# A change to a kernel

A Trainium2 kernel in Tile. Each change is traced through the code before it is run; then its result is given, and at the end why.

## The inputs

The reference program's inputs, by name, type and shape:

~~~text
x: float32 [1, 4096, 512]
ctx_1024: float32 [1, 3202, 512]
itok_BxS2_4_31999: int32 [1, 3202]
ctxb_2048x64: float32 [1, 3202, 64]
L0_xattn_A: float32 [64, 64]
L0_xattn_Bmat: float32 [512, 64]
L0_xattn_Cmat: float32 [64, 512]
L0_xattn_W_in: float32 [512, 512]
L0_xattn_b_in: float32 [512]
L0_xattn_W_qkv: float32 [1536, 512]
L0_xattn_b_qkv: float32 [1536]
L0_xattn_W_o: float32 [512, 512]
L0_xattn_b_o: float32 [512]
L0_xattn_W_prog: float32 [512, 64]
L0_xattn_b_prog: float32 [512]
L0_xattn_g1: float32 [512]
L0_xattn_beta1: float32 [512]
L0_xattn_g2: float32 [512]
L0_xattn_beta2: float32 [512]
~~~

## The kernel

This version passes the check below. Parts that the changes do not touch are left out, as marked.

~~~python
from contextlib import ExitStack
import concourse.bass as bass
import concourse.tile as tile
from concourse import mybir
from concourse.masks import make_identity
from concourse._compat import with_exitstack
F32 = mybir.dt.float32
BF16 = mybir.dt.bfloat16
I32 = mybir.dt.int32
AF = mybir.ActivationFunctionType
ALU = mybir.AluOpType
AX = mybir.AxisListType
PSUM = bass.MemoryType.PSUM
DRAM = bass.MemoryType.DRAM
T, S2, H, NH, HD, NS = 4096, 3202, 512, 8, 64, 64
P = 128
NC = H // P
NCH = 26
CK = 124
NDC = NCH // 2
GC = 4
QB = 512
NQB = T // QB
NT = QB // P
QU = QB // 2
LAG = 3
EPS = 1e-5
L = 16
WARM = 8
NCK = T // L // 2
TOL = 2.0**-21
def keys(c):
    return CK if c < GC else CK - 1
def key0(c):
    return c * (CK - 1) + min(c, GC)
# ... lines 36 to 58 left out
):
    nc = tc.nc
    dram = ctx.enter_context(tc.tile_pool(name="dram", bufs=1, space=DRAM))
    x1d = dram.tile([T, H], F32, name="x1d")
    kd = dram.tile([NC, NDC, P, 2 * CK], F32, name="kd")
    vd = dram.tile([NC, NDC, CK, 2, P], F32, name="vd")
    const = ctx.enter_context(tc.tile_pool(name="const", bufs=1))
    u = const.tile([P, L, NCK], F32, name="u")
    ident = const.tile([P, P], F32, name="ident")
    make_identity(nc, ident)
    ones = const.tile([P, HD], F32, name="ones")
    nc.vector.memset(ones, 1.0)
    neg_half = const.tile([P, 1], F32, name="neg_half")
    nc.gpsimd.memset(neg_half, -0.5)
    g1s = const.tile([P, NC], F32, name="g1s")
    be1s = const.tile([P, NC], F32, name="be1s")
    g2s = const.tile([P, NC], F32, name="g2s")
    be2s = const.tile([P, NC], F32, name="be2s")
    bqkv = const.tile([P, 3 * NC], F32, name="bqkv")
    wc = const.tile([P, NC, NS], F32, name="wc")
    bu = const.tile([P, 1], F32, name="bu")
    rowb = const.tile([P, H], F32, name="rowb")
    modb = const.tile([P, H], F32, name="modb")
    a_t = const.tile([P, P], F32, name="a_t")
    nc.vector.memset(a_t, 0.0)
    actx = ctx.enter_context(ExitStack())
    kv = actx.enter_context(tc.tile_pool(name="kv", bufs=1))
    wq = kv.tile([P, NC, H], F32, name="wq")
    wo = kv.tile([P, NC, H], F32, name="wo")
    ln = actx.enter_context(tc.tile_pool(name="ln", bufs=2))
    def normalize(xt, n, name, later=False, pool=None):
        pool = pool or ln
        st = pool.tile([P, nc.vector.BN_STATS_DIM], F32, tag="st", name=f"st_{name}")
        nc.vector.bn_stats(st[:n], xt[:n])
        mv = pool.tile([P, nc.vector.BN_AGGR_DIM], F32, tag="mv", name=f"mv_{name}")
        nc.vector.bn_aggr(mv[:n], st[:n])
        ve = pool.tile([P, 1], F32, tag="ve", name=f"ve_{name}")
        nc.gpsimd.tensor_scalar(ve[:n], mv[:n, 1:2], EPS, None, ALU.add)
        rstd = pool.tile([P, 1], F32, tag="rstd", name=f"rstd_{name}")
        nc.gpsimd.tensor_tensor(rstd[:n], ve[:n], neg_half[:n], ALU.pow)
        nmr = pool.tile([P, 1], F32, tag="nmr", name=f"nmr_{name}")
        nc.gpsimd.tensor_scalar(
            nmr[:n], mv[:n, 0:1], rstd[:n], -1.0, ALU.mult, ALU.mult
        )
        def scaled():
            xh = pool.tile([P, H], F32, tag="xh", name=f"xh_{name}")
            nc.scalar.activation(
                xh[:n], xt[:n], AF.Identity, bias=nmr[:n], scale=rstd[:n]
            )
            return xh
        return scaled if later else scaled()
    def transposes(pool, tag, xh, n, name):
        tp = pool.tile([P, NC, P], F32, tag=tag, name=f"tp_{name}")
        for c in range(NC):
            nc.tensor.transpose(
                tp[:, c, :n], xh[:n, c * P : (c + 1) * P], ident[:n, :n]
            )
        return tp[:, :, :n]
    xp_ = actx.enter_context(tc.tile_pool(name="xp", bufs=2))
    xnp = actx.enter_context(tc.tile_pool(name="xnp", bufs=2))
    qp = actx.enter_context(tc.tile_pool(name="qp", bufs=6))
    ps_m = actx.enter_context(tc.tile_pool(name="ps_m", bufs=2, space=PSUM))
    qt = {}
    def queries(Q, fetched=None):
        xns = []
        for half in range(2):
            xn = xnp.tile([P, NC, QU], F32, tag="xn", name=f"xn_{Q}_{half}")
            xns.append(xn)
            for t in range(NT // 2):
                r = Q * QB + half * QU + t * P
                if fetched:
                    xt = fetched[:, half * (NT // 2) + t, :]
                else:
                    xt = xp_.tile([P, H], F32, tag="x", name=f"x_{r}", bufs=3)
                    nc.sync.dma_start(xt, x[r : r + P, :])
                    yield False
                scaled = normalize(xt, P, f"x{r}", later=True)
                yield False
                yield False
                xh = scaled()
                yield False
                tp = transposes(ps_m, "m", xh, P, f"x{r}")
                yield True
                nc.scalar.copy(xn[:, :, t * P : (t + 1) * P], tp)
                yield False
                yield False
        for hp in range(NC):
            pq = ps_m.tile([P, 512], F32, tag="m", name=f"pq_{Q}_{hp}")
            for half in range(2):
                for i in range(NC):
                    nc.tensor.matmul(
                        pq[:, half * QU : (half + 1) * QU],
                        wq[:, i, hp * P : (hp + 1) * P],
                        xns[half][:, i, :],
                        start=(i == 0),
                        stop=(i == NC - 1),
                    )
            yield True
            t = qp.tile([P, QB], F32, tag="q", name=f"q_{Q}_{hp}")
            nc.scalar.activation(
                t, pq, AF.Identity, bias=bias[:, hp : hp + 1], scale=HD**-0.5
            )
            qt[Q, hp] = t
            yield False
    prep = ExitStack()
    kps = prep.enter_context(tc.tile_pool(name="kps", bufs=2, space=PSUM))
    wp = prep.enter_context(tc.tile_pool(name="wkv", bufs=1))
    cin = prep.enter_context(tc.tile_pool(name="cin", bufs=3))
    ctp = prep.enter_context(tc.tile_pool(name="cT", bufs=2))
    wsrc = wqkv_t.rearrange("(c p) o -> p c o", p=P)
    bias = const.tile([P, 3 * NC], F32, name="bias")
    wk = wp.tile([P, NC, H], F32, name="wk")
    wv = wp.tile([P, NC, H], F32, name="wv")
    raw = [wp.tile([P, NC, H], F32, name=f"raw_{k}") for k in "qkv"]
    def fetch_w(k, queue, part=slice(0, NC)):
        queue.dma_start(raw[k][:, part], wsrc[:, part, k * H : (k + 1) * H])
    def gain(k, w):
        for i in range(NC):
            nc.vector.tensor_scalar(
                w[:, i, :], raw[k][:, i, :], g1s[:, i : i + 1], None, ALU.mult
            )
    def shift(k):
        pr = ps_m.tile([P, 512], F32, tag="m", name=f"pr_{k}")
        for i in range(NC):
            nc.tensor.matmul(
                pr[0:1, :], be1s[:, i : i + 1], raw[k][:, i, :],
                start=(i == 0), stop=(i == NC - 1),
            )
        yield
        row = wp.tile([1, H], F32, name=f"shift_{k}")
        nc.vector.tensor_copy(row, pr[0:1, :])
        yield
        pb = ps_m.tile([P, 512], F32, tag="m", name=f"pb_{k}")
        for o in range(NC):
            nc.tensor.matmul(
                pb[:, o : o + 1], row[:, o * P : (o + 1) * P], ones[0:1, 0:1],
                start=True, stop=True,
            )
        yield
        nc.vector.tensor_tensor(
            bias[:, k * NC : (k + 1) * NC],
            pb[:, :NC],
            bqkv[:, k * NC : (k + 1) * NC],
            ALU.add,
        )
        yield
    def side():
        fetch_w(0, nc.scalar)
        yield from shift(2)
        win = wp.tile([P, NC, H], F32, name="win")
        nc.scalar.dma_start(win, w_in.rearrange("(c p) i -> p c i", p=P))
        bm = wp.tile([P, NC, NS], F32, name="bm")
        nc.scalar.dma_start(bm, bmat.rearrange("(c p) s -> p c s", p=P))
        bi = wp.tile([P, NC], F32, name="bi")
# ... lines 213 to 215 left out
        cb = wp.tile([P, S2 // P, NS], F32, name="cb")
        a = S2 // P * P
        nc.scalar.dma_start(cb, ctxb[:a, :].rearrange("(p c) d -> p c d", p=P))
        cb2 = wp.tile([S2 - a, NS], F32, name="cb2")
        nc.scalar.dma_start(cb2, ctxb[a:, :])
        x0 = wp.tile([P, NT, H], F32, name="x0")
# ... lines 222 to 225 left out
        wp_t = wp.tile([NS, H], F32, name="wp_t")
        nc.scalar.dma_start(wp_t, wprog_t)
        for k in (0, NS):
            nc.scalar.dma_start(a_t[k : k + NS, k : k + NS], at)
        yield
        nc.scalar.dma_start(wo, wo_t.rearrange("(c p) o -> p c o", p=P))
        pw = ps_m.tile([P, 512], F32, tag="m", name="pw")
        for c in range(NC):
            nc.tensor.matmul(
                pw[:NS, :], bm[:, c, :], win[:, c, :], start=(c == 0), stop=(c == NC - 1)
            )
        yield
        wct = wp.tile([NS, H], F32, name="wct")
        nc.vector.tensor_copy(wct, pw[:NS, :])
        yield
        pt = ps_m.tile([P, NC, P], F32, tag="m", name="pt")
        for i in range(NC):
            nc.tensor.transpose(
                pt[:, i, :NS], wct[:, i * P : (i + 1) * P], ident[:NS, :NS]
            )
        yield
        wcr = wp.tile([P, NC, NS], F32, name="wcr")
# ... lines 248 to 253 left out
        pb = ps_m.tile([P, 512], F32, tag="m", name="pb")
        for c in range(NC):
            nc.tensor.matmul(
                pb[:NS, 0:1], bm[:, c, :], bi[:, c : c + 1], start=(c == 0), stop=False
            )
# ... lines 259 to 265 left out
        sums = wp.tile([P, NS], F32, name="sums")
        nc.vector.tensor_reduce(sums, cb.rearrange("p c d -> p d c"), AX.X, ALU.add)
        nc.scalar.dma_start(x0, x[:QB, :].rearrange("(t p) h -> p t h", p=P))
        yield
        pm = ps_m.tile([P, 512], F32, tag="m", name="pm")
        for i, t in enumerate((sums, cb2)):
            n = t.shape[0]
            nc.tensor.matmul(
                pm[:NS, 0:1], t, ones[:n, 0:1], start=(i == 0), stop=(i == 1)
            )
        yield
        mean = wp.tile([NS, 1], F32, name="mean")
        nc.vector.tensor_scalar(mean, pm[:NS, 0:1], 1.0 / S2, None, ALU.mult)
        yield
        for dst, terms in (
            (modb, [(mean, wp_t)]),
            (rowb, [(bias[:, 2 * NC + c : 2 * NC + c + 1], wo[:, c, :]) for c in range(NC)]),
        ):
            pr = ps_m.tile([P, 512], F32, tag="m", name="pr")
            for i, (left, right) in enumerate(terms):
                nc.tensor.matmul(
                    pr, left.to_broadcast([left.shape[0], P]), right,
                    start=(i == 0), stop=(i == len(terms) - 1),
# ... lines 289 to 294 left out
    def load_chunk(c):
        if c < NCH:
            n = keys(c)
            xt = cin.tile([CK, H], F32, tag="cx", name=f"cx_{c}", bufs=8)
            nc.sync.dma_start(xt[:n], ctx_in[key0(c) : key0(c) + n, :])
            cxs[c] = xt
    def norm_chunk(c):
        if c < NCH:
            xhs[c] = normalize(cxs.pop(c), keys(c), f"c{c}", pool=cin)
    def turn_chunk(c):
        if c < NCH:
            g, n = c // GC, keys(c)
            if c % GC == 0:
                cts[g] = ctp.tile([P, NC, GC * CK], F32, tag="ct", name=f"ct_{g}")
            o = key0(c) - key0(g * GC)
            copy = nc.vector.tensor_copy if c % 2 else nc.scalar.copy
            copy(cts[g][:, :, o : o + n], transposes(kps, "t", xhs.pop(c), n, f"c{c}"))
    with tc.manual_schedule():
# ... lines 313 to 331 left out
        first = shift(1)
        for c in range(NCH):
# ... lines 334 to 337 left out
            pv = kps.tile([P, 512], F32, tag="v", name=f"pv_{c}")
# ... lines 339 to 347 left out
            vs = cin.tile([CK, NC, P], F32, tag="vs", name=f"vs_{c}")
# ... lines 349 to 362 left out
            for hp in range(NC):
                pk = kps.tile([P, 512], F32, tag="k", name=f"pk_{g}_{hp}")
# ... lines 365 to 372 left out
                ks = cin.tile([P, GC * CK], F32, tag="ks", name=f"ks_{g}_{hp}")
# ... lines 374 to 384 left out
    lctx = ExitStack()
    ps_s = lctx.enter_context(tc.tile_pool(name="ps_s", bufs=2, space=PSUM))
    ps_b = lctx.enter_context(tc.tile_pool(name="ps_b", bufs=1, space=PSUM))
    ps_o = lctx.enter_context(tc.tile_pool(name="ps_o", bufs=1, space=PSUM))
    accp = actx.enter_context(tc.tile_pool(name="accp", bufs=2))
    op = actx.enter_context(tc.tile_pool(name="op", bufs=6))
    small = actx.enter_context(tc.tile_pool(name="small", bufs=2))
    kp = lctx.enter_context(tc.tile_pool(name="kp", bufs=NDC))
    sp_ = lctx.enter_context(tc.tile_pool(name="sp_", bufs=NDC + LAG + 4))
    o_t = {}
    def scores(w, c):
        n, q = keys(2 * c), w["q"]
        s = ps_s.tile([P, 2, 2, QU], F32, tag="s", name=f"s_{w['name']}_{c}")
        for b in range(2):
            for a in range(2):
                r = slice(a * HD, (a + 1) * HD)
                nc.tensor.matmul(
                    s[:n, a, b, :],
                    kts[(*w["at"][:2], c)][r, b * n : (b + 1) * n],
                    q[r],
                    start=True,
                    stop=True,
                )
        t = sp_.tile([CK, 2, 2, QU], F32, tag="s", name=f"p_{w['name']}_{c}")
        w["s"][c] = t
        w["ps"] = s
        nc.scalar.copy(t[:n], s[:n])
    def running(w, c):
        n, s = keys(2 * c), w["ps"]
        if c == 0:
            w["top"] = w["s"][0]
            return
        before = w["top"]
        if c == 1:
            w["top"] = accp.tile([CK, 2, 2, QU], F32, tag="top", name=f"top_{w['name']}")
        nc.vector.tensor_tensor(w["top"][:n], s[:n], before[:n], ALU.max)
    def maximum(w):
        m = small.tile([P, 2, 2], F32, tag="m", name=f"m_{w['name']}")
        tps = []
        for t in range(2):
            tp = ps_m.tile([P, 2, 2, CK], F32, tag="m", name=f"tt_{w['name']}_{t}")
            tps.append(tp)
            for a in range(2):
                for b in range(2):
                    nc.tensor.transpose(
                        tp[:, a, b, :],
                        w["top"][:, a, b, t * P : (t + 1) * P],
                        ident[:CK, :CK],
                    )
        yield
        for t in range(2):
            nc.vector.tensor_reduce(
                m[:, t, :], tps[t].rearrange("p a b k -> p a (b k)"), AX.X, ALU.max
            )
        yield
        mb = ps_b.tile([P, 2, QU], F32, tag="b", name=f"mb_{w['name']}")
        w["mb"] = mb
        for t in range(2):
            for a in range(2):
                nc.tensor.transpose(
                    mb[:CK, a, t * P : (t + 1) * P],
                    m[:, t, a : a + 1].to_broadcast([P, CK]),
                    ident,
                )
    def subtract(w, c):
        n, t = keys(2 * c), w["s"][c]
        nc.vector.tensor_tensor(
            t[:n],
            t[:n],
            w["mb"][:n].unsqueeze(2).to_broadcast([n, 2, 2, QU]),
            ALU.subtract,
        )
    def weights(w, c):
        n, t = keys(2 * c), w["s"][c]
        nc.scalar.activation(t[:n], t[:n], AF.Exp)
        if w["last"] and c in PE_SUMS:
            return
        before = w.get("acc")
        if before is None:
            w["acc"] = t
            return
        if c == 1:
            w["acc"] = accp.tile([CK, 2, 2, QU], F32, tag="acc", name=f"acc_{w['name']}")
        nc.gpsimd.tensor_tensor(w["acc"][:n], t[:n], before[:n], ALU.add)
    def product(w, c):
        n, t = keys(2 * c), w["s"].pop(c)
        if c == 0:
            w["po"] = ps_o.tile([P, 2, QU], F32, tag="o", name=f"po_{w['name']}")
        for b in range(2):
            for a in range(2):
                nc.tensor.matmul(
                    w["po"][a * HD : (a + 1) * HD, 0, :],
                    vts[(*w["at"][:2], c)][:n, b, a * HD : (a + 1) * HD],
                    t[:n, a, b, :],
                    start=(c == 0 and b == 0),
                    stop=(c == NDC - 1 and b == 1),
                )
        if w["last"] and c in PE_SUMS:
            if c == PE_SUMS[0]:
                w["pd"] = ps_m.tile([P, 512], F32, tag="m", name=f"pd_{w['name']}")
            sums(w["pd"], t, n, c == PE_SUMS[0], False)
    def sums(pd, t, n, start, stop):
        for b in range(2):
            for a in range(2):
                nc.tensor.matmul(
                    pd[a * HD : (a + 1) * HD, :QU],
                    ones[:n],
                    t[:n, a, b, :],
                    start=(start and b == 0),
                    stop=(stop and b == 1),
                )
    def finish_last(w):
        Q, hp, half = w["at"]
        o = o_t[Q, hp][:, half * QU : (half + 1) * QU]
        nc.scalar.copy(o, w["po"][:, 0, :])
        sums(w["pd"], w["acc"], CK, False, True)
        rd = op.tile([P, QU], F32, tag="rd", name="rd_last", bufs=1)
        for t in range(2):
            nc.vector.reciprocal(
                rd[:, t * P : (t + 1) * P], w["pd"][:, t * P : (t + 1) * P]
            )
        nc.vector.tensor_tensor(o, o, rd, ALU.mult)
    def finish(w):
        Q, hp, half = w["at"]
        name = w["name"]
        if half == 0:
            o_t[Q, hp] = op.tile([P, QB], F32, tag="o", name=f"o_{Q}_{hp}")
        o = o_t[Q, hp][:, half * QU : (half + 1) * QU]
        nc.scalar.copy(o, w["po"][:, 0, :])
        acc = w["acc"]
        both = accp.tile([CK, 2, QU], F32, tag="both", name=f"both_{name}", bufs=1)
        nc.gpsimd.tensor_tensor(both, acc[:, :, 0, :], acc[:, :, 1, :], ALU.add)
        yield False
        yield False
        pd = ps_m.tile([P, 2, 2, CK], F32, tag="m", name=f"pd_{name}")
        for t in range(2):
            for a in range(2):
                nc.tensor.transpose(
                    pd[:, t, a, :], both[:, a, t * P : (t + 1) * P], ident[:CK, :CK]
                )
        yield True
        rd = small.tile([P, 2, 2], F32, tag="rd", name=f"rd_{name}")
        nc.vector.tensor_reduce(rd, pd, AX.X, ALU.add)
        nc.vector.reciprocal(rd, rd)
        wide = op.tile([P, 2, 2, HD], F32, tag="rd", name=f"wide_{name}", bufs=1)
        nc.scalar.copy(wide, rd.unsqueeze(3).to_broadcast([P, 2, 2, HD]))
        yield False
        yield False
        rb = ps_m.tile([P, 512], F32, tag="m", name=f"rb_{name}")
        for t in range(2):
            nc.tensor.transpose(
                rb[:, t * P : (t + 1) * P],
                wide[:, t].rearrange("p a d -> p (a d)"),
                ident,
            )
        yield True
        nc.vector.tensor_tensor(o, o, rb[:, :QU], ALU.mult)
        yield False
    def project(Q, tiles=range(NT), pools=None):
        xp, n_x, n_t = pools or (xp_, 3, 1)
        for t in tiles:
            r = Q * QB + t * P
            xt = xp.tile([P, H], F32, tag="x", name=f"xr_{r}", bufs=n_x)
            nc.sync.dma_start(xt, x[r : r + P, :])
            yield False
            nc.gpsimd.tensor_tensor(xt, xt, rowb, ALU.add)
            pa = ps_m.tile([P, H], F32, tag="m", name=f"pa_{r}")
            for c in range(NC):
                nc.tensor.matmul(
                    pa,
                    o_t[Q, c][:, t * P : (t + 1) * P],
                    wo[:, c, :],
                    start=(c == 0),
                    stop=(c == NC - 1),
                )
            yield True
            x1 = xp.tile([P, H], F32, tag="x1", name=f"x1_{r}")
            nc.vector.tensor_tensor(x1, pa, xt, ALU.add)
            scaled = normalize(x1, P, f"y{r}", later=True)
            xs = x1
            if Q == NQB - 1:
                nc.gpsimd.tensor_tensor(xt, x1, modb, ALU.add)
                xs = xt
            yield False
            yield False
            yield False
            xh = scaled()
            yield False
            nc.sync.dma_start(x1d[r : r + P, :], xs)
            tp = transposes(ps_m, "m", xh, P, f"y{r}")
            yield True
            xn = xp.tile([P, NC, P], F32, tag="xn2", name=f"xn2_{r}", bufs=n_t)
            nc.scalar.copy(xn, tp)
            yield False
            yield False
            half, c0 = divmod(r // L, NCK)
            hs = slice(half * NS, (half + 1) * NS)
            pu = ps_m.tile([P, P], F32, tag="m", name=f"pu_{r}")
            for c in range(NC):
                nc.tensor.matmul(
                    pu[hs], wc[:, c, :], xn[:, c, :], start=(c == 0), stop=(c == NC - 1)
                )
            yield True
            nc.vector.tensor_scalar(
                u[hs, :, c0 : c0 + P // L].rearrange("s j c -> s c j"),
                pu[hs].rearrange("s (c j) -> s c j", j=L),
                bu[hs],
                None,
                ALU.add,
            )
            yield False
    kts, vts = {}, {}
    def load_k(i, c):
        Q, hp, half = units[i]
        if half == 0:
            t = kp.tile([P, 2 * CK], F32, tag="k", name=f"k_{Q}_{hp}_{c}")
            n = 2 * keys(2 * c)
            nc.sync.dma_start(t[:, :n], kd[hp, c, :, :n])
            kts[Q, hp, c] = t
    def load_v(i, c):
        Q, hp, half = units[i]
        if half == 0:
            t = kp.tile([CK, 2, P], F32, tag="v", name=f"v_{Q}_{hp}_{c}")
            n = keys(2 * c)
            nc.sync.dma_start(t[:n], vd[hp, c, :n])
            vts[Q, hp, c] = t
    units = [(Q, hp, half) for Q in range(NQB) for hp in range(NC) for half in range(2)]
    steps = [(i, c) for i in range(len(units)) for c in range(NDC)]
    AHEAD = 4
    PE_SUMS = range(2, NDC, 2)
    ws, first, rest = {}, [], []
    held = {}
    def at(k):
        if 0 <= k < len(steps):
            return ws[steps[k][0]], steps[k][1]
    def background(more=True):
        for k, g in enumerate((first, rest)):
            for again in range(2):
                if not g or not (more or held.get(k)):
                    break
                was = held.get(k)
                held[k] = next(g[0], None)
                if held[k] is None:
                    g.pop(0)
                    continue
                if not was:
                    break
    with tc.manual_schedule():
        for g in range(AHEAD):
            load_k(*steps[g])
        for g in range(len(steps) + NDC + LAG + 2):
# ... lines 636 to 640 left out
            if g < len(steps):
                i, c = steps[g]
                Q, hp, half = units[i]
                if c == 0:
                    ws[i] = dict(
                        name=f"{Q}_{hp}_{half}", at=units[i], s={}, last=i == len(units) - 1,
                        q=qt[Q, hp][:, half * QU : (half + 1) * QU],
                    )
                    if (hp, half) == (1, 1) and Q + 1 < NQB:
                        rest.append(queries(Q + 1))
            now, prev, sub, exp, mul = at(g), at(g - 1), at(b), at(b - 1), at(b - 2)
            ends = {k: at(g - k)[0] for k in (1, 2, 3) if at(g - k) and at(g - k)[1] == NDC - 1}
            if 3 in ends and sub:
                subtract(*sub)
            if prev:
                running(*prev)
            if exp:
                weights(*exp)
            if now:
                scores(*now)
            if 3 not in ends and sub:
                subtract(*sub)
            if 2 in ends:
                next(ends[2]["max"])
            if mul:
                product(*mul)
                if mul[0]["last"] and mul[1] == NDC - 1:
                    finish_last(mul[0])
                elif mul[1] == NDC - 1:
                    first.append(finish(mul[0]))
                    if mul[0]["at"][1:] == (NC - 1, 1):
                        rest.insert(0, project(mul[0]["at"][0]))
            if 3 in ends:
                next(ends[3]["max"], None)
            background(more=1 not in ends)
            if 1 in ends:
                ends[1]["max"] = maximum(ends[1])
                next(ends[1]["max"])
        while first or rest:
            background()
    lctx.close()
    tp_ = ctx.enter_context(tc.tile_pool(name="tp_", bufs=1))
    x1r = x1d.rearrange("(v c j) o -> v j c o", v=2, j=L)
# ... lines 684 to 686 left out
    def fetch(v, j, c0, c1, name):
        if (v, j) not in rows or c0 == 0:
            rows[v, j] = tp_.tile([P, H], F32, tag="row", name=f"row_{name}_{v}_{j}", bufs=2 * L)
        t = rows[v, j][c0:c1]
        nc.sync.dma_start(t, x1r[v, j, c0:c1])
        if c0 == 0:
            nc.gpsimd.tensor_tensor(t, t, modb[:c1], ALU.add)
    tails = [project(NQB - 1, (t,), (tp_, NT, NT)) for t in range(NT)]
    for g in tails:
        next(g)
    for j in range(L):
        fetch(0, j, 0, NCK, "c")
        fetch(1, j, 0, done, "c")
    while tails:
        for g in list(tails):
            if next(g, None) is None:
                tails.remove(g)
    for j in range(L):
        fetch(1, j, done, NCK, "c")
    sp = tp_
    c2 = sp.tile([P, H], F32, name="c2")
    for k in (0, NS):
        nc.scalar.dma_start(c2[k : k + NS], cmat)
    a_half = sp.tile([P, P], F32, name="a_half")
    nc.vector.tensor_scalar(a_half, a_t, 0.5, None, ALU.mult)
    thp = ctx.enter_context(tc.tile_pool(name="thp", bufs=2))
    ps_z = ctx.enter_context(tc.tile_pool(name="ps_z", bufs=3, space=PSUM))
    ps_y = ctx.enter_context(tc.tile_pool(name="ps_y", bufs=3, space=PSUM))
    us = sp.tile([P, NCK], F32, name="us")
# ... lines 716 to 718 left out
    he = [sp.tile([P, NCK], F32, name=f"he{i}") for i in range(2)]
    h = sp.tile([P, L, NCK], F32, name="h")
    ok = sp.tile([P, NCK], F32, name="ok")
    def move(dst, t):
        nc.vector.tensor_copy(dst[:, 1:], t[:, : NCK - 1])
        nc.vector.tensor_copy(dst[NS:, 0:1], t[:NS, NCK - 1 :])
    def sweep(first, start, name, each=None):
        banks = {}
        for j in range(first, L):
            q = j // 4
            if q not in banks:
                z = ps_z.tile([P, 4, NCK], F32, tag="z", name=f"z_{name}_{q}")
# ... lines 731 to 747 left out
            th = thp.tile([P, NCK], F32, tag="th", name=f"th_{name}_{j}")
# ... lines 749 to 752 left out
    def output(j, name):
        s = thp.tile([P, NCK], F32, tag="st", name=f"st_{name}_{j}")
        nc.vector.scalar_tensor_tensor(s, h[:, j, :], 0.5, u[:, j, :], ALU.mult, ALU.add)
        pys = []
        for v in range(2):
            r = slice(v * NS, (v + 1) * NS)
            py = ps_y.tile([P, H], F32, tag="y", name=f"py_{name}_{j}_{v}")
            pys.append(py)
            nc.tensor.matmul(py, s[r], c2[r], start=True, stop=True)
        for v, py in enumerate(pys):
# ... lines 763 to 772 left out
    top = sp.tile([P, 1], F32, name="top")
# ... lines 774 to 777 left out
    df = sp.tile([P, NCK], F32, name="df")
# ... lines 779 to 784 left out
    bad = sp.tile([P, 1], F32, name="bad")
    nc.vector.tensor_reduce(bad, ok, AX.X, ALU.add, negate=True)
    nc.vector.tensor_scalar(bad, bad, float(NCK), None, ALU.add)
    pbad = ps_y.tile([P, H], F32, tag="y", name="pbad")
    nc.tensor.matmul(pbad[0:1, 0:1], bad, ones[:, 0:1], start=True, stop=True)
    nbad = sp.tile([1, 1], I32, name="nbad")
# ... lines 791 to 801 left out
def _columns(a):
    return a.reshape(-1, P).T
_L = "L0_xattn_"
_INS = [
# ... lines 806 to 824 left out
def kernel(**inputs):
# ... lines 826 to 832 left out
    for name, lay in _INS:
# ... lines 834 to 836 left out
        args.append(
            nc.dram_tensor(
# ... lines 839 to 841 left out
    args.append(nc.dram_tensor("out_dram", (T, H), F32, kind="ExternalOutput").ap())
# ... lines 843 to 847 left out
~~~

## The check

Each version is built for the chip and then run in the instruction-level simulator with its race detector on. The run must end, and the outputs must be finite and agree with the reference within bounds. A version can fail by a data race, a semaphore race, a deadlock, NaN or inf, wrong values, a read of memory that it has not written, or a refusal by the build. The simulator fills memory that was never written with NaN and refuses most reads of bytes that still belong to an earlier tile. Tile gives a tile its slot at its first write; tiles of one tag take their slots in the order in which the code first writes them, while other ready work may be reordered; a deadlock over slots is found when the kernel is built.

## Change 1, to the kernel above

~~~diff
--- before.py
+++ after.py
@@ -85,7 +85,7 @@
     kv = actx.enter_context(tc.tile_pool(name="kv", bufs=1))
     wq = kv.tile([P, NC, H], F32, name="wq")
     wo = kv.tile([P, NC, H], F32, name="wo")
-    ln = actx.enter_context(tc.tile_pool(name="ln", bufs=2))
+    ln = actx.enter_context(tc.tile_pool(name="ln", bufs=3))
     def normalize(xt, n, name, later=False, pool=None):
         pool = pool or ln
         st = pool.tile([P, nc.vector.BN_STATS_DIM], F32, tag="st", name=f"st_{name}")
@@ -107,6 +107,28 @@
             )
             return xh
         return scaled if later else scaled()
+    def normalized(xt, name, got):
+        xh = ln.tile([P, H], F32, tag="xh", name=f"xh_{name}")
+        total = ln.tile([P, 1], F32, tag="total", name=f"total_{name}")
+        nc.scalar.activation(xh, xt, AF.Identity, accum_out=total)
+        yield "head"
+        mean = ln.tile([P, 1], F32, tag="mean", name=f"mean_{name}")
+        nc.gpsimd.tensor_scalar(mean, total, -1.0 / H, None, ALU.mult)
+        yield "head"
+        yield "head"
+        square = ln.tile([P, 1], F32, tag="square", name=f"square_{name}")
+        nc.scalar.activation(xh, xt, AF.Square, bias=mean, accum_out=square)
+        yield "head"
+        ve = ln.tile([P, 1], F32, tag="ve", name=f"ve_{name}")
+        nc.gpsimd.tensor_scalar(ve, square, 1.0 / H, EPS, ALU.mult, ALU.add)
+        rstd = ln.tile([P, 1], F32, tag="rstd", name=f"rstd_{name}")
+        nc.gpsimd.tensor_tensor(rstd, ve, neg_half, ALU.pow)
+        nmr = ln.tile([P, 1], F32, tag="nmr", name=f"nmr_{name}")
+        nc.gpsimd.tensor_tensor(nmr, mean, rstd, ALU.mult)
+        yield "head"
+        yield "head"
+        nc.scalar.activation(xh, xt, AF.Identity, bias=nmr, scale=rstd)
+        got.append(xh)
     def transposes(pool, tag, xh, n, name):
         tp = pool.tile([P, NC, P], F32, tag=tag, name=f"tp_{name}")
         for c in range(NC):
@@ -115,51 +137,57 @@
             )
         return tp[:, :, :n]
     xp_ = actx.enter_context(tc.tile_pool(name="xp", bufs=2))
-    xnp = actx.enter_context(tc.tile_pool(name="xnp", bufs=2))
+    xnp = actx.enter_context(tc.tile_pool(name="xnp", bufs=1))
     qp = actx.enter_context(tc.tile_pool(name="qp", bufs=6))
-    ps_m = actx.enter_context(tc.tile_pool(name="ps_m", bufs=2, space=PSUM))
+    ps_m = actx.enter_context(tc.tile_pool(name="ps_m", bufs=1, space=PSUM))
+    ps_f = actx.enter_context(tc.tile_pool(name="ps_f", bufs=1, space=PSUM))
+    turns = [ps_m, ps_f]
+    def bank(name, shape=(P, 512)):
+        turns.reverse()
+        return turns[0].tile(list(shape), F32, tag="m", name=name)
     qt = {}
     def queries(Q, fetched=None):
-        xns = []
-        for half in range(2):
-            xn = xnp.tile([P, NC, QU], F32, tag="xn", name=f"xn_{Q}_{half}")
-            xns.append(xn)
-            for t in range(NT // 2):
-                r = Q * QB + half * QU + t * P
-                if fetched:
-                    xt = fetched[:, half * (NT // 2) + t, :]
-                else:
-                    xt = xp_.tile([P, H], F32, tag="x", name=f"x_{r}", bufs=3)
-                    nc.sync.dma_start(xt, x[r : r + P, :])
-                    yield False
-                scaled = normalize(xt, P, f"x{r}", later=True)
-                yield False
-                yield False
-                xh = scaled()
-                yield False
-                tp = transposes(ps_m, "m", xh, P, f"x{r}")
-                yield True
-                nc.scalar.copy(xn[:, :, t * P : (t + 1) * P], tp)
-                yield False
-                yield False
+        xn = xnp.tile([P, NC, QB], F32, tag="xn", name=f"xn_{Q}")
+        def load(t):
+            r = Q * QB + t * P
+            xt = xp_.tile([P, H], F32, tag="x", name=f"x_{r}", bufs=3)
+            nc.sync.dma_start(xt, x[r : r + P, :])
+            return xt
+        for t in range(NT):
+            name = f"x{Q}_{t}"
+            if fetched:
+                xh = normalize(fetched[:, t, :], P, name)
+                yield "pe"
+                tp = transposes(turns[t % 2], "m", xh, P, name)
+            else:
+                xt, got = load(t), []
+                yield "head"
+                yield "head"
+                yield from normalized(xt, name, got)
+                yield "pe"
+                tp = transposes(ps_m, "m", got[0], P, name)
+            yield "head"
+            nc.scalar.copy(xn[:, :, t * P : (t + 1) * P], tp)
         for hp in range(NC):
-            pq = ps_m.tile([P, 512], F32, tag="m", name=f"pq_{Q}_{hp}")
-            for half in range(2):
-                for i in range(NC):
-                    nc.tensor.matmul(
-                        pq[:, half * QU : (half + 1) * QU],
-                        wq[:, i, hp * P : (hp + 1) * P],
-                        xns[half][:, i, :],
-                        start=(i == 0),
-                        stop=(i == NC - 1),
-                    )
-            yield True
+            name = f"pq_{Q}_{hp}"
+            yield "pe"
+            pq = bank(name) if fetched else ps_m.tile([P, 512], F32, tag="m", name=name)
+            for i in range(NC):
+                nc.tensor.matmul(
+                    pq,
+                    wq[:, i, hp * P : (hp + 1) * P],
+                    xn[:, i, :],
+                    start=(i == 0),
+                    stop=(i == NC - 1),
+                )
+                if i < NC - 1 and not fetched:
+                    yield "pe"
+            yield "head"
             t = qp.tile([P, QB], F32, tag="q", name=f"q_{Q}_{hp}")
             nc.scalar.activation(
                 t, pq, AF.Identity, bias=bias[:, hp : hp + 1], scale=HD**-0.5
             )
             qt[Q, hp] = t
-            yield False
     prep = ExitStack()
     kps = prep.enter_context(tc.tile_pool(name="kps", bufs=2, space=PSUM))
     wp = prep.enter_context(tc.tile_pool(name="wkv", bufs=1))
@@ -178,7 +206,7 @@
                 w[:, i, :], raw[k][:, i, :], g1s[:, i : i + 1], None, ALU.mult
             )
     def shift(k):
-        pr = ps_m.tile([P, 512], F32, tag="m", name=f"pr_{k}")
+        pr = bank(f"pr_{k}")
         for i in range(NC):
             nc.tensor.matmul(
                 pr[0:1, :], be1s[:, i : i + 1], raw[k][:, i, :],
@@ -188,7 +216,7 @@
         row = wp.tile([1, H], F32, name=f"shift_{k}")
         nc.vector.tensor_copy(row, pr[0:1, :])
         yield
-        pb = ps_m.tile([P, 512], F32, tag="m", name=f"pb_{k}")
+        pb = bank(f"pb_{k}")
         for o in range(NC):
             nc.tensor.matmul(
                 pb[:, o : o + 1], row[:, o * P : (o + 1) * P], ones[0:1, 0:1],
@@ -229,7 +257,7 @@
             nc.scalar.dma_start(a_t[k : k + NS, k : k + NS], at)
         yield
         nc.scalar.dma_start(wo, wo_t.rearrange("(c p) o -> p c o", p=P))
-        pw = ps_m.tile([P, 512], F32, tag="m", name="pw")
+        pw = bank("pw")
         for c in range(NC):
             nc.tensor.matmul(
                 pw[:NS, :], bm[:, c, :], win[:, c, :], start=(c == 0), stop=(c == NC - 1)
@@ -238,7 +266,7 @@
         wct = wp.tile([NS, H], F32, name="wct")
         nc.vector.tensor_copy(wct, pw[:NS, :])
         yield
-        pt = ps_m.tile([P, NC, P], F32, tag="m", name="pt")
+        pt = bank("pt", (P, NC, P))
         for i in range(NC):
             nc.tensor.transpose(
                 pt[:, i, :NS], wct[:, i * P : (i + 1) * P], ident[:NS, :NS]
@@ -251,7 +279,7 @@
                 wc[:, i, :], wcr[:, i, :], g2s[:, i : i + 1], None, ALU.mult
             )
         yield
-        pb = ps_m.tile([P, 512], F32, tag="m", name="pb")
+        pb = bank("pb")
         for c in range(NC):
             nc.tensor.matmul(
                 pb[:NS, 0:1], bm[:, c, :], bi[:, c : c + 1], start=(c == 0), stop=False
@@ -267,7 +295,7 @@
         nc.vector.tensor_reduce(sums, cb.rearrange("p c d -> p d c"), AX.X, ALU.add)
         nc.scalar.dma_start(x0, x[:QB, :].rearrange("(t p) h -> p t h", p=P))
         yield
-        pm = ps_m.tile([P, 512], F32, tag="m", name="pm")
+        pm = bank("pm")
         for i, t in enumerate((sums, cb2)):
             n = t.shape[0]
             nc.tensor.matmul(
@@ -281,7 +309,7 @@
             (modb, [(mean, wp_t)]),
             (rowb, [(bias[:, 2 * NC + c : 2 * NC + c + 1], wo[:, c, :]) for c in range(NC)]),
         ):
-            pr = ps_m.tile([P, 512], F32, tag="m", name="pr")
+            pr = bank("pr")
             for i, (left, right) in enumerate(terms):
                 nc.tensor.matmul(
                     pr, left.to_broadcast([left.shape[0], P]), right,
@@ -390,7 +418,7 @@
     op = actx.enter_context(tc.tile_pool(name="op", bufs=6))
     small = actx.enter_context(tc.tile_pool(name="small", bufs=2))
     kp = lctx.enter_context(tc.tile_pool(name="kp", bufs=NDC))
-    sp_ = lctx.enter_context(tc.tile_pool(name="sp_", bufs=NDC + LAG + 4))
+    sp_ = lctx.enter_context(tc.tile_pool(name="sp_", bufs=NDC + LAG + 5))
     o_t = {}
     def scores(w, c):
         n, q = keys(2 * c), w["q"]
@@ -400,7 +428,7 @@
                 r = slice(a * HD, (a + 1) * HD)
                 nc.tensor.matmul(
                     s[:n, a, b, :],
-                    kts[(*w["at"][:2], c)][r, b * n : (b + 1) * n],
+                    kts[w["i"], c][r, b * n : (b + 1) * n],
                     q[r],
                     start=True,
                     stop=True,
@@ -420,10 +448,8 @@
         nc.vector.tensor_tensor(w["top"][:n], s[:n], before[:n], ALU.max)
     def maximum(w):
         m = small.tile([P, 2, 2], F32, tag="m", name=f"m_{w['name']}")
-        tps = []
         for t in range(2):
-            tp = ps_m.tile([P, 2, 2, CK], F32, tag="m", name=f"tt_{w['name']}_{t}")
-            tps.append(tp)
+            tp = ps_f.tile([P, 2, 2, CK], F32, tag="m", name=f"tt_{w['name']}_{t}")
             for a in range(2):
                 for b in range(2):
                     nc.tensor.transpose(
@@ -431,12 +457,11 @@
                         w["top"][:, a, b, t * P : (t + 1) * P],
                         ident[:CK, :CK],
                     )
-        yield
-        for t in range(2):
+            yield
             nc.vector.tensor_reduce(
-                m[:, t, :], tps[t].rearrange("p a b k -> p a (b k)"), AX.X, ALU.max
-            )
-        yield
+                m[:, t, :], tp.rearrange("p a b k -> p a (b k)"), AX.X, ALU.max
+            )
+            yield
         mb = ps_b.tile([P, 2, QU], F32, tag="b", name=f"mb_{w['name']}")
         w["mb"] = mb
         for t in range(2):
@@ -446,6 +471,7 @@
                     m[:, t, a : a + 1].to_broadcast([P, CK]),
                     ident,
                 )
+        yield
     def subtract(w, c):
         n, t = keys(2 * c), w["s"][c]
         nc.vector.tensor_tensor(
@@ -474,7 +500,7 @@
             for a in range(2):
                 nc.tensor.matmul(
                     w["po"][a * HD : (a + 1) * HD, 0, :],
-                    vts[(*w["at"][:2], c)][:n, b, a * HD : (a + 1) * HD],
+                    vts[w["i"], c][:n, b, a * HD : (a + 1) * HD],
                     t[:n, a, b, :],
                     start=(c == 0 and b == 0),
                     stop=(c == NDC - 1 and b == 1),
@@ -505,50 +531,57 @@
             )
         nc.vector.tensor_tensor(o, o, rd, ALU.mult)
     def finish(w):
+        name, acc = w["name"], w["acc"]
         Q, hp, half = w["at"]
-        name = w["name"]
         if half == 0:
             o_t[Q, hp] = op.tile([P, QB], F32, tag="o", name=f"o_{Q}_{hp}")
         o = o_t[Q, hp][:, half * QU : (half + 1) * QU]
         nc.scalar.copy(o, w["po"][:, 0, :])
-        acc = w["acc"]
         both = accp.tile([CK, 2, QU], F32, tag="both", name=f"both_{name}", bufs=1)
         nc.gpsimd.tensor_tensor(both, acc[:, :, 0, :], acc[:, :, 1, :], ALU.add)
-        yield False
-        yield False
-        pd = ps_m.tile([P, 2, 2, CK], F32, tag="m", name=f"pd_{name}")
+        yield "head"
+        yield "head"
+        yield "head"
+        yield "pe"
+        pd = ps_f.tile([P, 2, 2, CK], F32, tag="m", name=f"pd_{name}")
         for t in range(2):
             for a in range(2):
                 nc.tensor.transpose(
                     pd[:, t, a, :], both[:, a, t * P : (t + 1) * P], ident[:CK, :CK]
                 )
-        yield True
+        yield "head"
         rd = small.tile([P, 2, 2], F32, tag="rd", name=f"rd_{name}")
-        nc.vector.tensor_reduce(rd, pd, AX.X, ALU.add)
+        wide = op.tile([P, 2, 2, HD], F32, tag="rd", name=f"wide_{name}", bufs=1)
+        junk = wide.rearrange("p t a d -> p (t a d)")[:, :CK]
+        for t in range(2):
+            for a in range(2):
+                nc.scalar.activation(
+                    junk, pd[:, t, a, :], AF.Identity, accum_out=rd[:, t, a : a + 1]
+                )
+        yield "head"
         nc.vector.reciprocal(rd, rd)
-        wide = op.tile([P, 2, 2, HD], F32, tag="rd", name=f"wide_{name}", bufs=1)
         nc.scalar.copy(wide, rd.unsqueeze(3).to_broadcast([P, 2, 2, HD]))
-        yield False
-        yield False
-        rb = ps_m.tile([P, 512], F32, tag="m", name=f"rb_{name}")
+        yield "head"
+        yield "pe"
+        rb = ps_f.tile([P, 512], F32, tag="m", name=f"rb_{name}")
         for t in range(2):
             nc.tensor.transpose(
                 rb[:, t * P : (t + 1) * P],
                 wide[:, t].rearrange("p a d -> p (a d)"),
                 ident,
             )
-        yield True
+        yield "head"
         nc.vector.tensor_tensor(o, o, rb[:, :QU], ALU.mult)
-        yield False
-    def project(Q, tiles=range(NT), pools=None):
-        xp, n_x, n_t = pools or (xp_, 3, 1)
+    def project(Q, tiles, pools=None):
+        xp, n_x, n_t, ps = pools or (xp_, 3, 2, ps_m)
         for t in tiles:
             r = Q * QB + t * P
             xt = xp.tile([P, H], F32, tag="x", name=f"xr_{r}", bufs=n_x)
             nc.sync.dma_start(xt, x[r : r + P, :])
-            yield False
+            yield "head"
             nc.gpsimd.tensor_tensor(xt, xt, rowb, ALU.add)
-            pa = ps_m.tile([P, H], F32, tag="m", name=f"pa_{r}")
+            yield "pe"
+            pa = ps.tile([P, H], F32, tag="m", name=f"pa_{r}")
             for c in range(NC):
                 nc.tensor.matmul(
                     pa,
@@ -557,78 +590,82 @@
                     start=(c == 0),
                     stop=(c == NC - 1),
                 )
-            yield True
+                if c < NC - 1:
+                    yield "pe"
+            yield "head"
             x1 = xp.tile([P, H], F32, tag="x1", name=f"x1_{r}")
             nc.vector.tensor_tensor(x1, pa, xt, ALU.add)
-            scaled = normalize(x1, P, f"y{r}", later=True)
-            xs = x1
-            if Q == NQB - 1:
+            if pools:
+                scaled = normalize(x1, P, f"y{r}", later=True)
                 nc.gpsimd.tensor_tensor(xt, x1, modb, ALU.add)
-                xs = xt
-            yield False
-            yield False
-            yield False
-            xh = scaled()
-            yield False
-            nc.sync.dma_start(x1d[r : r + P, :], xs)
-            tp = transposes(ps_m, "m", xh, P, f"y{r}")
-            yield True
+                yield "head"
+                got = [scaled()]
+                nc.sync.dma_start(x1d[r : r + P, :], xt)
+            else:
+                got = []
+                yield "head"
+                nc.sync.dma_start(x1d[r : r + P, :], x1)
+                yield from normalized(x1, f"y{r}", got)
+            yield "pe"
+            tp = transposes(ps, "m", got[0], P, f"y{r}")
+            yield "head"
             xn = xp.tile([P, NC, P], F32, tag="xn2", name=f"xn2_{r}", bufs=n_t)
             nc.scalar.copy(xn, tp)
-            yield False
-            yield False
+            yield "pe"
             half, c0 = divmod(r // L, NCK)
             hs = slice(half * NS, (half + 1) * NS)
-            pu = ps_m.tile([P, P], F32, tag="m", name=f"pu_{r}")
+            pu = ps.tile([P, P], F32, tag="m", name=f"pu_{r}")
             for c in range(NC):
                 nc.tensor.matmul(
                     pu[hs], wc[:, c, :], xn[:, c, :], start=(c == 0), stop=(c == NC - 1)
                 )
-            yield True
-            nc.vector.tensor_scalar(
+            yield "head"
+            nc.scalar.activation(
                 u[hs, :, c0 : c0 + P // L].rearrange("s j c -> s c j"),
                 pu[hs].rearrange("s (c j) -> s c j", j=L),
-                bu[hs],
-                None,
-                ALU.add,
-            )
-            yield False
+                AF.Identity,
+                bias=bu[hs],
+            )
     kts, vts = {}, {}
     def load_k(i, c):
-        Q, hp, half = units[i]
-        if half == 0:
-            t = kp.tile([P, 2 * CK], F32, tag="k", name=f"k_{Q}_{hp}_{c}")
-            n = 2 * keys(2 * c)
-            nc.sync.dma_start(t[:, :n], kd[hp, c, :, :n])
-            kts[Q, hp, c] = t
+        t = kp.tile([P, 2 * CK], F32, tag="k", name=f"k_{i}_{c}", bufs=AHEAD + 2)
+        n = 2 * keys(2 * c)
+        nc.sync.dma_start(t[:, :n], kd[units[i][1], c, :, :n])
+        kts[i, c] = t
     def load_v(i, c):
-        Q, hp, half = units[i]
-        if half == 0:
-            t = kp.tile([CK, 2, P], F32, tag="v", name=f"v_{Q}_{hp}_{c}")
-            n = keys(2 * c)
-            nc.sync.dma_start(t[:n], vd[hp, c, :n])
-            vts[Q, hp, c] = t
+        t = kp.tile([CK, 2, P], F32, tag="v", name=f"v_{i}_{c}", bufs=AHEAD + 5)
+        n = keys(2 * c)
+        nc.sync.dma_start(t[:n], vd[units[i][1], c, :n])
+        vts[i, c] = t
     units = [(Q, hp, half) for Q in range(NQB) for hp in range(NC) for half in range(2)]
     steps = [(i, c) for i in range(len(units)) for c in range(NDC)]
     AHEAD = 4
     PE_SUMS = range(2, NDC, 2)
-    ws, first, rest = {}, [], []
-    held = {}
+    ws = {}
+    beside = {"finish": [], "a": [], "b": [], "queries": []}
+    waits, owner = {}, []
     def at(k):
         if 0 <= k < len(steps):
             return ws[steps[k][0]], steps[k][1]
-    def background(more=True):
-        for k, g in enumerate((first, rest)):
-            for again in range(2):
-                if not g or not (more or held.get(k)):
-                    break
-                was = held.get(k)
-                held[k] = next(g[0], None)
-                if held[k] is None:
-                    g.pop(0)
-                    continue
-                if not was:
-                    break
+    def advance(k, what):
+        if not beside[k] or waits.get(k, "head") != what:
+            return False
+        waits[k] = next(beside[k][0], None)
+        if waits[k] is None:
+            beside[k].pop(0)
+            waits.pop(k)
+        return True
+    def heads():
+        for k in beside:
+            if advance(k, "head") and owner == [k]:
+                owner.clear()
+    def tail():
+        if advance("finish", "pe"):
+            return
+        for k in owner or ("a", "b", "queries"):
+            if advance(k, "pe"):
+                owner[:] = [k]
+                break
     with tc.manual_schedule():
         for g in range(AHEAD):
             load_k(*steps[g])
@@ -643,41 +680,49 @@
                 Q, hp, half = units[i]
                 if c == 0:
                     ws[i] = dict(
-                        name=f"{Q}_{hp}_{half}", at=units[i], s={}, last=i == len(units) - 1,
+                        i=i, name=f"{Q}_{hp}_{half}", at=units[i], s={}, last=i == len(units) - 1,
                         q=qt[Q, hp][:, half * QU : (half + 1) * QU],
                     )
-                    if (hp, half) == (1, 1) and Q + 1 < NQB:
-                        rest.append(queries(Q + 1))
+                    if (hp, half) == (1, 0) and Q + 1 < NQB:
+                        beside["queries"].append(queries(Q + 1))
             now, prev, sub, exp, mul = at(g), at(g - 1), at(b), at(b - 1), at(b - 2)
             ends = {k: at(g - k)[0] for k in (1, 2, 3) if at(g - k) and at(g - k)[1] == NDC - 1}
             if 3 in ends and sub:
                 subtract(*sub)
             if prev:
                 running(*prev)
+            for k in (2, 3):
+                if k in ends:
+                    next(ends[k]["max"])
             if exp:
                 weights(*exp)
+            heads()
             if now:
                 scores(*now)
             if 3 not in ends and sub:
                 subtract(*sub)
-            if 2 in ends:
-                next(ends[2]["max"])
             if mul:
-                product(*mul)
+                w, c = mul
+                for k in (c - 1, c) if c % 2 else (c,) if c == NDC - 1 else ():
+                    product(w, k)
                 if mul[0]["last"] and mul[1] == NDC - 1:
                     finish_last(mul[0])
                 elif mul[1] == NDC - 1:
-                    first.append(finish(mul[0]))
+                    beside["finish"].append(finish(mul[0]))
+                    waits["finish"] = "head"
+                    advance("finish", "head")
                     if mul[0]["at"][1:] == (NC - 1, 1):
-                        rest.insert(0, project(mul[0]["at"][0]))
-            if 3 in ends:
-                next(ends[3]["max"], None)
-            background(more=1 not in ends)
-            if 1 in ends:
-                ends[1]["max"] = maximum(ends[1])
-                next(ends[1]["max"])
-        while first or rest:
-            background()
+                        for k in range(2):
+                            beside["ab"[k]].append(project(mul[0]["at"][0], range(k, NT, 2)))
+            for k in (1, 2, 3):
+                if k in ends:
+                    w = ends[k]
+                    if k == 1:
+                        w["max"] = maximum(w)
+                    next(w["max"])
+            if not ends:
+                tail()
+        assert not any(beside.values()), beside
     lctx.close()
     tp_ = ctx.enter_context(tc.tile_pool(name="tp_", bufs=1))
     x1r = x1d.rearrange("(v c j) o -> v j c o", v=2, j=L)
@@ -691,7 +736,9 @@
         nc.sync.dma_start(t, x1r[v, j, c0:c1])
         if c0 == 0:
             nc.gpsimd.tensor_tensor(t, t, modb[:c1], ALU.add)
-    tails = [project(NQB - 1, (t,), (tp_, NT, NT)) for t in range(NT)]
+    lastx = ExitStack()
+    ps_t = lastx.enter_context(tc.tile_pool(name="ps_t", bufs=5, space=PSUM))
+    tails = [project(NQB - 1, (t,), (tp_, NT, NT, ps_t)) for t in range(NT)]
     for g in tails:
         next(g)
     for j in range(L):
@@ -701,6 +748,7 @@
         for g in list(tails):
             if next(g, None) is None:
                 tails.remove(g)
+    lastx.close()
     for j in range(L):
         fetch(1, j, done, NCK, "c")
     sp = tp_
~~~

### Trace

**Step 1. Hunks in order.**
- `ln` goes from 2 to 3 buffers. `normalized` is new: tags `xh`, `total`, `mean`, `square`, `ve`, `rstd`, `nmr`.
- `xnp` has one [P,4,512] tile. `ps_m` drops to 1 bank, `ps_f` adds 1, and `bank` alternates them.
- `queries`, `shift` and `side` are re-cut and use `bank`.
- `sp_` gets 21 slots. K/V keys become `(i, c)`.
- `maximum` uses one `ps_f` bank twice. `finish` uses `ps_f` and ScalarE sums.
- `project` becomes two generators, and `xn2` gets 2 slots.
- `load_k` has 6 slots, `load_v` has 9, and every unit loads.
- A scheduler of `heads`, `tail` and `owner` is added, and products are paired.
- `ps_t` has 5 banks in the tail.

**Step 2. PSUM banks.** Prep: 1+1 plus `kps` t, v, k at 2 each = 8. Loop: 1+1, `ps_s` 2 slots of 4 KiB = 4, `ps_b` 1, `ps_o` 1 = 8. Tail: 2+5 = 7. After `lastx.close()`: 2+3+3 = 8. The Trainium skill's PSUM page gives 8 banks of 2 KiB, so all phases fit.

**Step 3. SBUF.** In the loop, `sp_` adds 4 KiB, `ln.xh` 2 KiB and `xn2` 2 KiB, while `kp` loses 7 K slots and 4 V slots, about 11 KiB. `xn` stays at 8 KiB, so the loop shrinks. Prep grows by about 4 KiB. Its printed tiles come to roughly 197 KiB of 208, and no printed line pushes it over.

**Step 4. `normalized` arithmetic and operands.** `mean` is total × −1/512, so `Square` with that bias gives (x−μ)². `ve` is the mean square plus EPS, and `nmr` is −μ·rstd. The operands are SBUF tiles. The two scratch writes of `xh` precede its final write on ScalarE. The accumulated columns are read by GpSimd through tracked dependencies.

**Step 5. The lag.** The line giving `b` is left out. The loop bound `len(steps) + NDC + LAG + 2` puts the last `at(b - 2)` at the last g only if b = g−16, so mul = g−18. A unit ending at c=12 is therefore multiplied at c=4, two units later in index.

**Step 6. `maximum` calls.** It has five yields. The calls are late at end+1 (tt_0), early at end+2 (reduce 0), late (tt_1), early at end+3 (reduce 1), late (mb). Five calls meet five yields, with no StopIteration. At end+3 `sub` is c=12 of the previous unit and is emitted early, before the new `mb` takes the single `ps_b` slot. The next step subtracts c=0 with the new `mb`.

**Step 7. Can `ps_f` deadlock?** `maximum` holds it in steps with c=0,1,2. `finish` is appended at c=4 and advanced at once. The following heads reach "pe" at c=7, where pd is written. It is read at c=8, `rb` is written at c=10 and read at c=11. The intervals are disjoint, so one slot suffices.

**Step 8. Can `project` read `o` before its final multiply?** Let s0 be the step that appends both. Generator a loads at s0+1, adds `rowb` at s0+2, and its first matmul (c=0) goes in that step's tail. At s0+3 finish takes the tail for pd. At s0+4 and s0+5 a issues c=1 and c=2. At s0+6 finish takes the tail for rb. At s0+7 `heads()` emits `o, o, rb`, and only afterwards does `tail()` issue c=3, the sole reader of that last `o`. The margin is zero steps but the order is right. With s0 at c=4, s0+7 is c=11, so no `ends` step intervenes.

**Step 9. Single `ps_m` slot.** `owner` is set by a "pe" and cleared only by that generator's next head, which emits the reader of `pa`, `tp`, `pu` or `pq`. No second first write comes between. The last unit's `pd` sits in `ps_m` after projections and queries have ended.

**Step 10. Deadline for `qt[Q+1, 0]`.** Queries start at relative step 26. Each tile takes about 9 steps uncontended, then 4 "pe" slots per `pq`. Projections need 24 slots, queries 20, and finish 2 per unit, against 10 tails per unit. From step 17 to 104 about 67 tails meet about 58 uses. Projections end near step 70, so q_0 arrives before 104. `qp` with 6 slots needs hp 0 and 1 released by the fourth write; unit 3 ends at 51.

**Step 11. `o` slots.** Six slots hold four old tiles plus two new ones at steps 30 and 56. The third new one comes at 82, after the old projections' last `pa`, near 55.

**Step 12. Pairing and `sp_`.** c=1 issues products 0 and 1, up to c=11 issuing 10 and 11, and c=12 goes alone. At `scores(g)` the live tiles are g−19 to g, 20 of 21. `po` is first written at c=1, after the earlier copy emitted at c=12. The `start` and `stop` flags still mark first and last.

**Step 13. K and V.** K lives g to g+4, 5 of 6. The `load_v` call is left out; a lookahead of up to six steps before the product still fits 9.

**Step 14. `finish` sums.** `junk` covers 124 of `wide`'s 256 floats. The later copy into `wide` is the same engine with a tracked overlap. `rd` gets four columns, all written before `reciprocal`. pd columns 0–495 are written by the transposes.

**Step 15. Shared `ln` tags.** Only a, b and queries hold tiles, one per tag each, against 3 slots. In the tail, four generators share three `xh` slots outside the manual schedule. There the transposes of the first can run ahead of the fourth's write, so no cycle forms. `ps_t` holds four `pa` and still admits a `tp`.

**Step 16. Prep `bank`.** Each generator reads its bank before taking another. How lines 313–384 interleave `shift(1)` with `side` is left out, so strict alternation there cannot be checked.

**Step 17. Forecast.** No fault follows from the printed lines. The riskiest access is `project`'s c=3 read of `o_t`, closed by `heads()` preceding `tail()` with finish first in `beside`. The remaining doubt is bank alternation in prep, which would be a deadlock. A pass is expected.

Verdict before the run: it passes the check (chance of passing: 79 in 100).

### Result

The version passed the check. It also gave the right result on a Trainium2 chip.

## Why change 1 passed

A near version deadlocked:

~~~text
DeadlockException: Deadlock detected!
Tile xh_y384_4610 (needed by I-4612, InstActivation from kernel.py::113) is waiting for a slot of tag 'xh' of pool 'ln' (bufs=2); all of that tag's slots are held by xh_x2_1_4245, xh_y256_4411.
Tile v_1_2_0_4875 (needed by I-4876, InstDMACopy from kernel.py::642) is waiting for a slot of tag 'v' of pool 'kp' (bufs=13); all of that tag's slots are held by v_1_1_0_4240, v_1_1_10_4493, v_1_1_11_4513, v_1_1_12_4545, v_1_1_1_4265, v_1_1_2_4287, v_1_1_3_4313, v_1_1_4_4335, v_1_1_5_4363, v_1_1_6_4383, v_1_1_7_4405, v_1_1_8_4438, v_1_1_9_4461.
If the tiles on a line above must be live at the same time, raise bufs= for their tag or give some of them another tag.
[cut]
~~~

From that version to this one (the hunks that bear on the fault; 4 others are left out):

~~~diff
--- before.py
+++ after.py
@@ -86,5 +86,5 @@
     wq = kv.tile([P, NC, H], F32, name="wq")
     wo = kv.tile([P, NC, H], F32, name="wo")
-    ln = actx.enter_context(tc.tile_pool(name="ln", bufs=2))
+    ln = actx.enter_context(tc.tile_pool(name="ln", bufs=3))
     def normalize(xt, n, name, later=False, pool=None):
         pool = pool or ln
@@ -629,17 +629,13 @@
     kts, vts = {}, {}
     def load_k(i, c):
-        Q, hp, half = units[i]
-        if half == 0:
-            t = kp.tile([P, 2 * CK], F32, tag="k", name=f"k_{Q}_{hp}_{c}")
-            n = 2 * keys(2 * c)
-            nc.sync.dma_start(t[:, :n], kd[hp, c, :, :n])
-            kts[Q, hp, c] = t
+        t = kp.tile([P, 2 * CK], F32, tag="k", name=f"k_{i}_{c}", bufs=AHEAD + 2)
+        n = 2 * keys(2 * c)
+        nc.sync.dma_start(t[:, :n], kd[units[i][1], c, :, :n])
+        kts[i, c] = t
     def load_v(i, c):
-        Q, hp, half = units[i]
-        if half == 0:
-            t = kp.tile([CK, 2, P], F32, tag="v", name=f"v_{Q}_{hp}_{c}")
-            n = keys(2 * c)
-            nc.sync.dma_start(t[:n], vd[hp, c, :n])
-            vts[Q, hp, c] = t
+        t = kp.tile([CK, 2, P], F32, tag="v", name=f"v_{i}_{c}", bufs=AHEAD + 5)
+        n = keys(2 * c)
+        nc.sync.dma_start(t[:n], vd[units[i][1], c, :n])
+        vts[i, c] = t
     units = [(Q, hp, half) for Q in range(NQB) for hp in range(NC) for half in range(2)]
     steps = [(i, c) for i in range(len(units)) for c in range(NDC)]
~~~

The likeliest break was the `xh` tag of `ln`. `normalized` first writes `xh` and releases it only after the later transposes in the "pe" phase. Generators "a", "b" and "queries" each run it, and `tail()` lets one owner use the single `ps_m` bank while `heads()` starts the others. Three `xh` tiles can therefore be live at once, and `ln` with `bufs=3` holds them.

The near version had `bufs=2`. Its message names the case: `xh_x2_1` (queries) and `xh_y256` (project "a") hold both slots while `xh_y384` (project "b") waits. Under `tc.manual_schedule()`, the transposes that would free them likely stand behind that ScalarE write.

The second line shows `v_1_2_0` waiting on 13 V tiles of `v_1_1`. There the tiles served both halves. Here every unit loads its own, with `bufs=AHEAD + 5` = 9 and `bufs=AHEAD + 2` = 6 for K. That V wait is likely a knock-on of the stopped products; the message is cut, and no run tries either edit alone.

The rule is slot liveness: under `tc.manual_schedule()`, a tag needs as many slots as tiles live together in the emitted order, where what would free one stands behind the write that waits for a slot. It comes from the message and the code.

The trace in hindsight. Step 15 decided it: "Only a, b and queries hold tiles, one per tag each, against 3 slots", the count the near run fails at 2.

Step 8 is false: c=3 is not "the sole reader of that last `o`". The last `finish` has half 1 and writes columns 256 to 511; that first tile of "a" reads columns 0 to 127. Tiles 2 and 3 read the new columns, later. Step 17 repeats it as the riskiest access.

Step 16 left the prep bank order open; the pass shows no deadlock there. Steps 5, 13 and 16 rest on left-out lines. Step 3's "roughly 197 KiB" and the "near" steps in 10 and 11 are estimates.

To carry over. When generators interleave under a manual schedule and share a pool tag, count how many can stand between a tile's first write and its last read, and compare that with `bufs`.
